# A change to a kernel

A Trainium2 kernel in raw Bass. Each change is traced through the code before it is run; then its result is given, and at the end why.

## The inputs

From the reference program:

~~~python
kernel_name = 'mk_vit_tower_d4_tok_img768_r4_236d19'
~~~

The reference program's inputs, by name, type and shape:

~~~text
x: float32 [16, 3, 96, 96]
L0_tok_W: float32 [768, 192]
L0_tok_b: float32 [192]
L0_attn_w_qkv: float32 [576, 192]
L0_attn_b_qkv: float32 [576]
L0_attn_w_proj: float32 [192, 192]
L0_attn_b_proj: float32 [192]
L0_ffn_w_gate: float32 [192, 16]
L0_ffn_expert_bias: float32 [16]
L0_ffn_wg: float32 [16, 192, 384]
L0_ffn_wu: float32 [16, 192, 384]
L0_ffn_wd: float32 [16, 384, 192]
L0_ffn_swg: float32 [192, 384]
L0_ffn_swu: float32 [192, 384]
L0_ffn_swd: float32 [384, 192]
L1_attn_Wq: float32 [192, 192]
L1_attn_bq: float32 [192]
L1_attn_Wk: float32 [192, 192]
L1_attn_bk: float32 [192]
L1_attn_Wv: float32 [192, 192]
L1_attn_bv: float32 [192]
L1_ffn_wq: float32 [192, 192]
L1_ffn_bq: float32 [192]
L1_ffn_wk: float32 [192, 192]
L1_ffn_bk: float32 [192]
L1_ffn_wv: float32 [192, 192]
L1_ffn_bv: float32 [192]
L1_ffn_wo: float32 [192, 192]
L1_ffn_bo: float32 [192]
L1_ffn_ln1_g: float32 [192]
L1_ffn_ln1_b: float32 [192]
L1_ffn_ln2_g: float32 [192]
L1_ffn_ln2_b: float32 [192]
L1_ffn_fc1_w: float32 [768, 192]
L1_ffn_fc1_b: float32 [768]
L1_ffn_fc2_w: float32 [192, 768]
L1_ffn_fc2_b: float32 [192]
L1_ffn_r_ln_g: float32 [192]
L1_ffn_r_ln_b: float32 [192]
L1_ffn_r_in_w: float32 [128, 192]
L1_ffn_r_in_b: float32 [128]
L1_ffn_r_o1_w: float32 [128, 256]
L1_ffn_r_o1_b: float32 [128]
L1_ffn_r_o2_w: float32 [64, 128]
L1_ffn_r_o2_b: float32 [64]
L1_ffn_r_o3_w: float32 [4, 64]
L1_ffn_r_o3_b: float32 [4]
L1_ffn_lra_down: float32 [3, 64, 192]
L1_ffn_lra_up: float32 [3, 192, 64]
L2_attn_A: float32 [192, 16]
L2_attn_W_delta: float32 [192, 192]
L2_attn_delta_bias: float32 [192]
L2_attn_W_B: float32 [3072, 192]
L2_attn_W_C: float32 [3072, 192]
L2_ffn_Wg: float32 [128, 192]
L2_ffn_e_bias: float32 [128]
L2_ffn_W_gate_up: float32 [128, 192, 928]
L2_ffn_W_down: float32 [128, 464, 192]
L2_ffn_Wsg: float32 [192, 928]
L2_ffn_Wsu: float32 [192, 928]
L2_ffn_Wsd: float32 [928, 192]
L3_attn_W_qkv: float32 [192, 576]
L3_attn_b_qkv: float32 [576]
L3_attn_W_proj: float32 [192, 192]
L3_attn_b_proj: float32 [192]
L3_ffn_gate_w: float32 [192, 16]
L3_ffn_gate_b: float32 [16]
L3_ffn_fc1_w: float32 [16, 192, 384]
L3_ffn_fc1_b: float32 [16, 384]
L3_ffn_ln_w: float32 [16, 384]
L3_ffn_ln_b: float32 [16, 384]
L3_ffn_fc2_w: float32 [16, 384, 192]
L3_ffn_fc2_b: float32 [16, 192]
~~~

## The kernel

This version passes the check below. Parts that the changes do not touch are left out, as marked.

~~~python
from contextlib import ExitStack
import numpy as np
import concourse.bass as bass
from concourse import mybir
F32 = mybir.dt.float32
F32R = mybir.dt.float32r
U32 = mybir.dt.uint32
BF16 = mybir.dt.bfloat16
ALU = mybir.AluOpType
ACT = mybir.ActivationFunctionType
AX = mybir.AxisListType
IMAGES, SEQ, DIM = 16, 36, 192
TOKENS = IMAGES * SEQ
Q = 96
HALF = TOKENS // 2
# ... lines 16 to 18 left out
TILE = 96
TILES = TOKENS // TILE
HEADS, HEAD_DIM = 12, 16
# ... lines 22 to 26 left out
BRIDGE = 2
STEP = 4
ZEROS = 6
SETS = 2
EPS = 1e-5
R = 128
# ... lines 33 to 39 stand in the diff
    _m["groups"] = -(-_steps // (SETS * _m["group"]))
    _m["blocks"] = STEP * (SETS * _m["group"] * _m["groups"] + 1)
MAX_BLOCKS = max(_m["blocks"] for _m in MOE.values())
SPARE = 8 * TILE * (TILES + 1)
GROUPS = {
    "const": [("ident", 128, 128), ("ones", 128, 128), ("mean192", 128, 256), ("before", 128, 128), ("upto", 128, 128),
# ... lines 46 to 56 left out
            ("rin", 128, 2 * 128), ("rinb", 128, 1), ("ro1", 128, 2 * 128), ("ro1b", 128, 1),
            ("ro2", 128, 64), ("ro2b", 64, 1), ("ro3", 64, 4), ("ro3b", 128, 4),
            ("ldown", 128, 2 * DIM), ("lup01", 128, 256), ("lup2", 64, 256)],
# ... lines 60 to 66 stand in the diff
    def __init__(self, nc, ctx, dram):
        self.nc, self.dram, self.of_layer = nc, dram, []
        self.h, self.xn = (ctx.enter_context(nc.sbuf_tensor(x, [128, 2, TOKENS], F32)) for x in ("h", "xn"))
        self.psum = ctx.enter_context(nc.psum_tensor("bank", [128, 8 * 512], F32))
        self.bank = [self.psum[:, 512 * i:512 * i + 512] for i in range(8)]
        self.loaded = {g: ctx.enter_context(nc.semaphore(f"loaded_{g}")) for g in GROUPS}
# ... lines 73 to 76 left out
        self.p, self.full, self.packed = {}, {}, {}
# ... lines 78 to 86 left out
        self.rows_bf = {k: ctx.enter_context(nc.sbuf_tensor(f"rows_bf{k}", [128, R, k], BF16))
                        for k in (2, 4, 6)}
        self.iota_bf = ctx.enter_context(nc.sbuf_tensor("iota_bf", [128, MAX_BLOCKS], BF16))
        self.x_rows = {k: nc.dram_tensor(f"x_rows_{k}", [TILE * (TILES + 1), 256 + m["experts"]], F32, kind="Internal").ap()
                       for k, m in MOE.items()}
        self.y_rows = {k: nc.dram_tensor(f"y_rows_{k}", [SPARE + R * m["blocks"], DIM], F32, kind="Internal").ap()
                       for k, m in MOE.items()}
        self.shifts = nc.dram_tensor("shifts", [16, DIM], F32, kind="Internal").ap()
        self.fc2_b = ctx.enter_context(nc.sbuf_tensor("fc2_b", [16, DIM], F32))
        self.shared_in = {k: ctx.enter_context(nc.semaphore(f"shared_in_{k}")) for k in ("L0", "L2")}
# ... lines 97 to 101 left out
    def sem(self, name):
        s = self.nc.alloc_semaphore(name)
        self.of_layer.append(s)
        return s
    def load_table(self, func):
        at = self.table_loads
        self.table_loads += 1
        self.nc.scalar.activation(self.unread[:, at:at + 1], self.p["ones"][:, 0:1], func)
# ... lines 110 to 113 left out
def cols(ap, n):
    return ap.rearrange("p (n m) -> p n m", n=n)
def spread(ap, axis, n):
    a = ap.unsqueeze(axis)
    shape = list(a.shape)
    shape[axis] = n
    return a.broadcast_to(shape)
def half_of(u):
    return slice(64 * (u % 2), 64 * (u % 2) + 64)
# ... lines 123 to 126 left out
        mm = pe.matmul(out[half_of(u), :], by_feature[:, 128:DIM], moving, start=True, stop=True)
# ... lines 128 to 130 left out
    def link(ins):
        count[0] += 1
        ins.then_inc(sem, 1)
        eng.wait_ge(sem, count[0])
    return link
def load_all(T):
    nc = T.nc
    with ExitStack() as ctx:
# ... lines 139 to 145 left out
        def _(sp):
# ... lines 147 to 155 left out
            rows = T.y_rows["L2"][8 * TILE:SPARE, :].rearrange("(i p k) d -> p i k d", p=TILE, k=8)
# ... lines 157 to 163 left out
            dve.tensor_copy(T.ones_bf[:, :], T.p["ones"])
            dve.tensor_copy(T.before_bf[:, :], T.p["before"])
# ... lines 166 to 179 left out
        def _(act):
            for u in range(4):
                m, s = u // 2, HALF * (u % 2)
                act.wait_ge(products, u + 1)
                act.activation(T.h[:, m, s:s + HALF], T.bank[u][:, 0:HALF], ACT.Identity,
                               bias=T.p["tokb"][:, m:m + 1])
def wake(T, bank, n):
    for _ in range(n):
        T.nc.tensor.matmul(bank[:, :], T.p["ones"], T.packed["const"][:, 0:512], start=True, stop=True)
def layer_norm(T, name, x, out, meanwhile=None, on_pool=None, affine=(), func=None, again=None):
    nc = T.nc
    HT, mean = TILES // 2, cols(T.p["mean192"], 2)
    with ExitStack() as ctx:
        xc = ctx.enter_context(nc.sbuf_tensor(f"{name}_xc", [128, 2, TOKENS], F32))
        sq = ctx.enter_context(nc.sbuf_tensor(f"{name}_sq", [128, 2, TOKENS], F32))
        sd = ctx.enter_context(nc.sbuf_tensor(f"{name}_sd", [TILE, TILES], F32))
        inv = ctx.enter_context(nc.sbuf_tensor(f"{name}_inv", [TILE, TILES], F32))
# ... lines 197 to 205 left out
        centred = T.sem(f"{name}_centred")
        squared = T.sem(f"{name}_squared")
        variances = T.sem(f"{name}_variances")
        deviations = T.sem(f"{name}_deviations")
        inverted = T.sem(f"{name}_inverted")
# ... lines 211 to 311 left out
def linear(T, name, outs, terms, lhsT, rhs, by_act=None, by_dve=None, size=Q, after=None, on_pool=None, planes=False, bridge=0):
# ... lines 313 to 370 left out
def values_by_token(T, name, x, w, v, group, bias=None, clear=None):
# ... lines 372 to 407 left out
def wide_attention(T, name, qk, v, softmax_scale, linear_scale, take, size=Q):
    nc = T.nc
    per = PAIRS // 2
    with ExitStack() as ctx:
        sm = ctx.enter_context(nc.sbuf_tensor(f"{name}_sm", [PAIR, PAIRS, PAIR], F32))
        probs_t = ctx.enter_context(nc.sbuf_tensor(f"{name}_pt", [PAIR, PAIRS, PAIR], F32))
        mx = ctx.enter_context(nc.sbuf_tensor(f"{name}_mx", [PAIR, PAIRS], F32))
        total = ctx.enter_context(nc.sbuf_tensor(f"{name}_total", [PAIR, PAIRS], F32))
        sem = lambda what: T.sem(f"{name}_{what}")
# ... lines 417 to 489 left out
def head_attention(T, name, qk, wide, v, vb, att, sparse, also=None):
# ... lines 491 to 497 left out
        def sb(what, shape, dt=F32):
            return ctx.enter_context(nc.sbuf_tensor(f"{name}_{what}", shape, dt))
        sem = lambda what: T.sem(f"{name}_{what}")
# ... lines 501 to 671 left out
    RING = 9
    def __init__(self, T, ctx):
        nc, self.T, self.E, self.C = T.nc, T, MOE["L3"]["experts"], MOE["L3"]["chunks"]
        self.I = MOE["L3"]["width"]
        self.w = [ctx.enter_context(nc.sbuf_tensor(f"sw_w{j}", [128, self.C * DIM], F32)) for j in range(self.RING)]
        self.cols = [ctx.enter_context(nc.sbuf_tensor(f"sw_cols{j}", [128, self.C * 48], F32)) for j in range(self.RING)]
        self.shift = ctx.enter_context(nc.sbuf_tensor("sw_shift", [64, DIM], F32))
        self.loaded = [T.sem(f"sw_loaded{j}") for j in range(self.RING)]
        self.summed, self.shift_in, self.stored = (T.sem(f"sw_{x}") for x in ("summed", "shift_in", "stored"))
    def load(self, sp, first, end):
        for e in range(first, end):
            j = e % self.RING
            if e >= self.RING:
                sp.wait_ge(self.summed, e - self.RING + 1)
            sp.dma_start(self.w[j][:, :], self.T.dram["L3w2"][e, :, 0:self.C * DIM]).then_inc(self.loaded[j], 16)
            sp.dma_start(self.cols[j][:, :], self.T.dram["L3cols"][e, :, :]).then_inc(self.loaded[j], 16)
# ... lines 688 to 704 left out
        dve.tensor_tensor(self.T.fc2_b[:, :], self.T.p["L3b2"], bank[0:16, 0:DIM], ALU.add)
def head_projections(T, name, x, w, wv, qk, qkb, v, wide, router=None, extra=None):
    nc = T.nc
    VU, RING = IMAGES // 2, 4
    ring = T.bank[2:6]
    with ExitStack() as ctx:
        sem = lambda what: T.sem(f"{name}_{what}")
# ... lines 712 to 831 left out
    def __init__(self, T, ctx, y, yr, xa, bits):
        sb = lambda what, shape: ctx.enter_context(T.nc.sbuf_tensor(f"b1_{what}", shape, F32))
        self.T, self.y, self.yr, self.xa, self.bits = T, y, yr, xa, bits
        self.e, self.gb, self.h1 = (sb(x, [128, TOKENS]) for x in ("e", "gb", "h1"))
        self.h2, self.g, self.lg = sb("h2", [64, TOKENS]), sb("g", [128, IMAGES]), sb("lg", [128, 2, TOKENS])
        (self.xa_in, self.e_made, self.e_in, self.g_in, self.gb_in, self.h1_made, self.h1_in, self.h2_made, self.h2_in,
         self.logits_made, self.lg_in, self.chosen) = map(
            lambda x: T.sem(f"b1_{x}"), ("xa_in", "e_made", "e_in", "g_in", "gb_in", "h1_made", "h1_in", "h2_made", "h2_in",
                                         "logits_made", "lg_in", "chosen"))
        self.logit_bank = T.bank[0], T.bank[1], T.bank[6], T.bank[7]
# ... lines 842 to 897 left out
        for i, bank in enumerate(self.logit_bank):
# ... lines 899 to 919 left out
def biased(T, out, bias, func=ACT.Identity):
# ... lines 921 to 936 left out
        w2 = cols(p["l0proj"], 2)
# ... lines 938 to 950 left out
def layer1_block(T):
    nc, p = T.nc, T.p
    with ExitStack() as outer:
# ... lines 954 to 956 left out
        bits = outer.enter_context(nc.sbuf_tensor("b1_bits", [128, 2, TOKENS], F32))
        sel = outer.enter_context(nc.sbuf_tensor("b1_sel", [128, 2, TOKENS], F32))
        inv = outer.enter_context(nc.sbuf_tensor("b1_inv", [128, 2, TOKENS], F32))
        xa = outer.enter_context(nc.sbuf_tensor("b1_xa", [128, 2, TOKENS], F32))
        with ExitStack() as ctx:
            def sb(what, shape):
                return ctx.enter_context(nc.sbuf_tensor(f"b1_{what}", shape, F32))
# ... lines 964 to 981 left out
            def sb(what, shape):
                return ctx.enter_context(nc.sbuf_tensor(f"b1_{what}", shape, F32))
# ... lines 984 to 1003 left out
            def sb(what, shape):
                return ctx.enter_context(nc.sbuf_tensor(f"b1_{what}", shape, F32))
# ... lines 1006 to 1026 left out
        def sb(what, shape, dt=F32):
            return ctx.enter_context(nc.sbuf_tensor(f"ssm_{what}", shape, dt))
        sem = lambda what: T.sem(f"ssm_{what}")
# ... lines 1030 to 1041 left out
        loaded = [sem(f"loaded{i}") for i in range(NW)]
# ... lines 1043 to 1195 left out
class Experts:
    def __init__(self, T, key, ctx):
        nc, m = T.nc, MOE[key]
        self.T, self.key, self.ctx = T, key, ctx
        self.E, self.K, self.B, self.C = m["experts"], m["pairs"], m["blocks"], m["chunks"]
        self.I, self.group, self.groups = m["width"], m["group"], m["groups"]
# ... lines 1202 to 1207 left out
        self.rows_in = [self.sb(f"rows_in{s}", [R, STEP], U32) for s in range(SETS)]
        self.norm = self.sb("norm", [TILE, TILES])
        self.w1 = [self.sb(f"w1_{j}", [128, self.W1]) for j in range(STEP)]
        self.w2 = [self.sb(f"w2_{j}", [128, self.W2]) for j in range(STEP)]
        self.shift = [self.sb(f"shift{j}", [128, DIM]) for j in range(STEP if key == "L3" else 0)]
        self.xr = [self.sb(f"xr{j}", [R, 256 + self.E]) for j in range(SETS * STEP)]
        self.loaded = [T.sem(f"{key}_loaded{j}") for j in range(SETS * STEP)]
        self.gathered = [T.sem(f"{key}_gathered{j}") for j in range(SETS * STEP)]
        self.idx_in = T.sem(f"{key}_idx_in")
    def sb(self, what, shape, dt=F32):
        return self.ctx.enter_context(self.T.nc.sbuf_tensor(f"{self.key}_{what}", shape, dt))
    def load(self, sp, b, j):
        e = sp.value_load(self.plan[0:1, bass.ds(b, 1)], min_val=0, max_val=self.E - 1)
        sp.dma_start(self.w1[j][:, :], self.w1_d[bass.ds(e, 1), :, :].rearrange("e p n -> (e p) n")).then_inc(self.loaded[j], 16)
        sp.dma_start(self.w2[j][:, :], self.w2_d[bass.ds(e, 1), :, :].rearrange("e p n -> (e p) n")).then_inc(self.loaded[j], 16)
        if self.shift:
            sp.dma_start(self.shift[j][:, :], self.T.shifts[bass.ds(e, 1), :].broadcast_to([128, DIM])).then_inc(self.loaded[j], 16)
    def gather(self, pool, j):
        at = self.rows_in[j // STEP][:, j % STEP:j % STEP + 1]
        pool.indirect_dma_start(self.xr[j][:, :], None, self.x_rows[:, :], bass.IndirectOffsetOnAxis(ap=at, axis=0))\
            .then_inc(self.gathered[j], 16)
class Shared:
    HID, RING = 6, 4
    def __init__(self, T, key, ctx):
        nc, m = T.nc, MOE[key]
        sb = lambda what, shape: ctx.enter_context(nc.sbuf_tensor(f"{key}_{what}", shape, F32))
        self.T, self.C = T, m["chunks"] * (2 if key == "L2" else 1)
        self.N = m["width"] // m["chunks"]
        if key == "L0":
            self.s1 = sb("s1", [128, T.dram["L0s1"].shape[1]])[:, :]
            self.s2 = sb("s2", [128, T.dram["L0s2"].shape[1]])[:, :]
        else:
            self.s1, self.s2 = T.shared_L2
        self.w1, self.w2 = cols(self.s1, 2), cols(self.s2[0:self.N, 0:self.C * 256], self.C)
        self.weights_in = T.shared_in[key]
        self.hid, self.up = sb("s_hid", [self.N, self.HID, HALF]), sb("s_up", [self.N, self.C, HALF])
        self.made, self.out, self.hidden, self.down, self.in_h = (T.sem(f"{key}_s_{x}") for x in ("made", "out", "hidden", "down", "in_h"))
    def first(self, pe, s, bank, start, end):
        for f in range(start // 2, end // 2):
            for c in range(2):
                for part in range(2):
# ... lines 1249 to 1252 left out
                    lanes = half_of(u) if c else slice(0, 128)
# ... lines 1254 to 1264 left out
    def take(self, act, s, bank):
        if s:
            act.wait_ge(self.down, 2)
        for u in range(2 * self.C):
# ... lines 1269 to 1271 left out
            if u % 2 == 0:
                if v >= self.HID:
                    act.wait_ge(self.hidden, v - self.HID + 1)
                act.activation(self.hid[:, v % self.HID, :], got, ACT.Silu).then_inc(self.out, 1)
            else:
                act.copy(self.up[:, u // 2, :], got).then_inc(self.out, 1)
    def products(self, eng, s, start, end):
        for f in range(start, end):
            v = self.C * s + f
            eng.wait_ge(self.out, 2 * v + 2)
            eng.tensor_tensor(self.up[:, f, :], self.hid[:, v % self.HID, :], self.up[:, f, :], ALU.mult).then_inc(self.hidden, 1)
    def add(self, dve, s, bank):
        for mo in range(2):
            at = slice(HALF * s, HALF * s + HALF)
# ... lines 1286 to 1291 stand in the diff
        T, key = X.T, X.key
        self.X, self.T, self.K = X, T, X.K
        sb = lambda what, shape: ctx.enter_context(T.nc.sbuf_tensor(f"{key}_{what}", shape, F32))
        self.got = space[0:TILE, 0:TILES * X.K * DIM].rearrange("p (i k d) -> p i k d", i=TILES, k=X.K)
        self.acc = sb("acc", [TILE, TILES, DIM]) if key == "L0" else cols(T.packed["L1a"][0:TILE, 0:TILES * DIM], TILES)
        self.summed_y = cols(T.packed["tok"][0:TILE, 0:TILES * DIM], TILES)
        self.all_stored = T.sem(f"{key}_all_stored")
        self.fetched = [T.sem(f"{key}_fetched{i}") for i in range(2)]
        self.added, self.scaled, self.turned, self.step = (T.sem(f"{key}_{x}") for x in ("added", "y_scaled", "y_turned", "sum_step"))
        self.h_turned, self.out_made, self.out_stored = (T.sem(f"{key}_{x}") for x in ("h_turned", "out_made", "out_stored"))
    def sp(self, sp):
        rows = self.X.y_rows[8 * TILE:SPARE, :].rearrange("(i p k) d -> p i k d", p=TILE, k=8)
        sp.wait_ge(self.all_stored, 1)
        for half in range(2):
            at = slice(TILES // 2 * half, TILES // 2 * half + TILES // 2)
            sp.dma_start(self.got[:, at, :, :], rows[:, at, 0:self.K, :]).then_inc(self.fetched[half], 16)
        if not self.X.shared:
            out = self.T.dram["out"].rearrange("(i p) d -> p i d", p=TILE)
            for half in range(2):
                at = slice(TILES // 2 * half, TILES // 2 * half + TILES // 2)
                sp.wait_ge(self.out_made, TILES // 2 * (half + 1))
                sp.dma_start(out[:, at, :], self.summed_y[:, at, :]).then_inc(self.out_stored, 16)
            sp.wait_ge(self.out_stored, 32)
    def dve(self, dve):
        T, K, got, acc, HT = self.T, self.K, self.got, self.acc, TILES // 2
# ... lines 1317 to 1339 stand in the diff
        self.X.shared.add(dve, 1, 4)
        dve.wait_ge(self.X.shared.in_h, 4)
        for half in range(2):
            for c in range(2):
                at = slice(HALF * half, HALF * half + HALF)
                dve.wait_ge(self.turned, 2 * half + c + 1)
# ... lines 1346 to 1353 left out
    def pe(self, pe):
        T, HT = self.T, TILES // 2
# ... lines 1356 to 1367 left out
        for half in range(2):
            for c in range(2):
                for j in range(HT):
                    pe.wait_ge(self.scaled, HT * half + j + 1)
                    mm = into_plane(pe, c, T.bank[2 * half + c][:, TILE * j:TILE * j + TILE], self.summed_y[:, HT * half + j, :],
                                    T.p["ident"][0:TILE, 0:TILE])
                mm.then_inc(self.turned, 1)
        wake(T, T.bank[7], BRIDGE)
def experts(T, key):
# ... lines 1377 to 1387 stand in the diff
def route(X):
    T, key = X.T, X.key
    nc, p = T.nc, T.p
# ... lines 1391 to 1396 stand in the diff
        sem = lambda what: T.sem(f"{key}_{what}")
        xrow = sb("xrow", [TILE, TILES, 256 + E])
        value = xrow[:, :, 256:256 + E]
        choice, marked, left = (sb(x, [TILE, TILES, E]) for x in ("choice", "marked", "left"))
        best = sb("best", [TILE, TILES, 8])
        mask = sb("mask", [TILE, TILES, E], BF16)
        keep = sb("keep", [TILE, TILES, E]) if CAP < TOKENS else mask
        slot, slot8 = sb("slot", [TILE, TILES, E]), sb("slot8", [TILE, TILES, 8])
        slot_u, pos_u = sb("slot_u", [TILE, TILES, 8], U32), sb("pos_u", [TILE, TILES, 8], U32)
# ... lines 1406 to 1412 stand in the diff
        picked = sb("picked", [TILE, TILES, E])
        stat = sb("stat", [TILE, TILES])
        if not shared:
            b2_of = sb("b2_of", [E, TOKENS])
        (logits_made, x_turned, xt_in, valued, chosen, lowered, masked, counted, located, kept, blocks_known, ends_made,
         started, compared, planned, plan_known, paired, pairs_used, indexed, table_known, x_stored, step,
         b2_made, picks, picks_turned, picks_in) = map(
            sem, ("logits_made", "x_turned", "xt_in", "valued", "chosen", "lowered", "masked", "counted", "located", "kept",
# ... lines 1421 to 1433 left out
        def _(pe):
# ... lines 1435 to 1466 left out
            for g in range(2):
                at = T.bank[g][0:TILE, 0:HT * E]
                pe.matmul(at, T.before_bf[0:TILE, 0:TILE], mask[:, HT * g:HT * g + HT, :], start=True, stop=False)
                for i in range(HT * g + HT - 1):
                    first = max(i + 1, HT * g) - HT * g
# ... lines 1472 to 1489 left out
            pe.matmul(T.bank[2][0:1, 8:8 + B], p["ones"][0:E, 0:1], past[:, :], start=True, stop=True).then_inc(planned, 1)
            if shared:
# ... lines 1492 to 1498 stand in the diff
                    mm = pe.matmul(T.bank[3][0:R, 0:B], at_row[i % 2][:, :, k], at_block[i % 2][:, k, :],
                                   start=(i == 0 and k == 0), stop=(i == TILES - 1 and k == K - 1))
# ... lines 1501 to 1522 stand in the diff
                for g in range(2):
                    act.wait_ge(logits_made, g + 1)
                    act.activation(value[:, HT * g:HT * g + HT, :], cols(T.bank[g][0:TILE, 0:HT * E], HT), ACT.Sigmoid)\
                        .then_inc(valued, 1)
            for u in range(TILES // 2):
                act.wait_ge(x_turned, u + 1)
# ... lines 1529 to 1543 stand in the diff
                shared.products(pool, 0, 0, shared.C - late)
            pool.wait_ge(table_known, 1)
            pool.tensor_copy(X.rows_in[0][:, :], X.idx[:, 0:STEP, 0]).then_inc(X.idx_in, 1)
            pool.wait_ge(X.idx_in, 1)
            pool.wait_ge(x_stored, 16)
# ... lines 1549 to 1558 stand in the diff
                    dve.wait_ge(valued, g + 1)
                    ins = dve.tensor_tensor(choice[:, at, :], value[:, at, :], spread(gate_bias, 1, HT), ALU.add)
                else:
                    dve.wait_ge(logits_made, g + 1)
                    ins = dve.tensor_tensor(choice[:, at, :], cols(T.bank[g][0:TILE, 0:HT * E], HT), spread(gate_bias, 1, HT), ALU.add)
# ... lines 1564 to 1566 left out
            for i in range(TILES):
                ins = dve.max(best[:, i, :], choice[:, i, :])
            link(ins)
            if key != "L2":
                dve.tensor_tensor(marked[:, :, :], choice[:, :, :], best[:, :, 0:1].broadcast_to([TILE, TILES, E]), ALU.subtract)\
                    .then_inc(lowered, 1)
            top = MOE[key]["top"]
            link(dve.memset(best[:, :, top:8], 3.0e38))
# ... lines 1575 to 1592 stand in the diff
                                   ALU.is_gt))
            dve.tensor_reduce(nblk[:, :], over[:, :], AX.X, ALU.add).then_inc(blocks_known, 1)
            if CAP < TOKENS:
                for g in range(2):
                    at = slice(HT * g, HT * g + HT)
                    dve.wait_ge(located, g + 1)
                    dve.scalar_tensor_tensor(keep[:, at, :], cols(T.bank[g][0:TILE, 0:HT * E], HT), float(CAP), mask[:, at, :],
                                             ALU.is_lt, ALU.mult).then_inc(kept, 1)
# ... lines 1601 to 1605 left out
            for g in range(2):
                at = slice(HT * g, HT * g + HT)
                dve.wait_ge(started, g + 1)
                ins = dve.scalar_tensor_tensor(slot[:, at, :], cols(T.bank[g][0:TILE, 0:HT * E], HT), float(R), keep[:, at, :],
                                               ALU.add, ALU.mult)
                link(ins)
            for i in range(TILES):
                ins = dve.max(slot8[:, i, :], slot[:, i, :])
# ... lines 1614 to 1618 left out
            link(dve.tensor_copy(pos[:, :, :], pos_u[:, :, :]))
            link(dve.tensor_tensor(base[:, :, :], slot8[:, :, :], pos[:, :, :], ALU.subtract))
            vtok = cols(p["vtok"], TILES)
# ... lines 1622 to 1628 stand in the diff
                ins.then_inc(paired, 1)
            dve.wait_ge(pairs_used, TILES)
            got = T.bank[3][0:R, 0:B]
# ... lines 1632 to 1635 left out
            dve.scalar_tensor_tensor(X.idx[:, :, 0], tile[:, :], TILE / R, lane[:, :], ALU.mult, ALU.add).then_inc(table_known, 1)
            dve.wait_ge(table_known, 1)
# ... lines 1638 to 1644 left out
            if key != "L3":
                link(dve.tensor_tensor(picked[:, :, :], value[:, :, :], mask[:, :, :], ALU.mult))
                link(dve.tensor_reduce(stat[:, :], picked[:, :, :], AX.X, ALU.add))
                if key == "L2":
# ... lines 1649 to 1657 stand in the diff
                for u in range(4):
                    mo, s = u // 2, u % 2
                    at = slice(HALF * s, HALF * s + HALF)
                    dve.wait_ge(b2_made, u + 1)
                    dve.tensor_tensor(T.h[:, mo, at], T.h[:, mo, at], T.bank[4 + u][:, 0:HALF], ALU.add)
def run_blocks(X):
    T, key = X.T, X.key
    nc, p = T.nc, T.p
    B, I, C, N, E, group = X.B, X.I, X.C, X.N, X.E, X.group
    BUFS = SETS * STEP
    gate_bank, up_bank = (T.bank[0], T.bank[2]), (T.bank[1], T.bank[3])
    turn_bank, down_bank = (T.bank[4], T.bank[5]), (T.bank[6], T.bank[7])
    with ExitStack() as ctx:
        def sb(what, shape, n=STEP):
            return [ctx.enter_context(nc.sbuf_tensor(f"{key}_{what}{j}", shape, F32)) for j in range(n)]
        sem = lambda what: T.sem(f"{key}_{what}")
        more = sb("more", [128, STEP * (X.W1 + X.W2)], 1)[0]
        more1, more2 = cols(more[:, 0:STEP * X.W1], STEP), cols(more[:, STEP * X.W1:STEP * (X.W1 + X.W2)], STEP)
        w1, w2 = X.w1 + [more1[:, j, :] for j in range(STEP)], X.w2 + [more2[:, j, :] for j in range(STEP)]
        X.w1, X.w2 = w1, w2
        xr = X.xr
        xt, hid, act_out, y = sb("xtb", [128, 2, R]), sb("hid", [N, C, R]), sb("act", [N, C, R]), sb("yb", [R, DIM], BUFS)
        rows_out = [ctx.enter_context(nc.sbuf_tensor(f"{key}_rows_out{h}", [R, STEP], U32)) for h in range(SETS)]
        first = sb("first", [1, SETS], 1)[0]
        stored = [sem(f"stored{h}") for h in range(SETS)]
        turned, xt_in, gate, up, acted, hidden, down, y_in, out_known, noted = map(
# ... lines 1684 to 1750 left out
        def _(pe):
            pe.sem_inc(y_in, STEP)
            turn(pe, 0, 1, 0)
            def step(r, q, s):
                def upwards(j):
# ... lines 1756 to 1763 left out
                    for f in range(C):
                        at = 2 * I + N * f
                        for a, made in ((0, gate), (1, up)):
                            half = slice(64 * a, 64 * a + 64)
# ... lines 1768 to 1771 left out
                def downwards(j):
                    pe.wait_ge(hidden, q * STEP + j + 1)
                    pe.wait_ge(y_in, q * STEP + j + STEP - 1)
                    wd = cols(w2[s + j][0:N, 0:C * DIM], C)
                    for f in range(C):
                        mm = pe.matmul(down_bank[j % 2][0:R, 0:DIM], act_out[j][:, f, :], wd[:, f, :], start=(f == 0), stop=(f == C - 1))
                    mm.then_inc(down, 1)
# ... lines 1779 to 1826 left out
def run_normed_blocks(X):
    T, key = X.T, X.key
    nc, p = T.nc, T.p
    B, I, C, N, E, group = X.B, X.I, X.C, X.N, X.E, X.group
    BUFS = SETS * STEP
    up_bank, turn_bank, down_bank = (T.bank[0], T.bank[1]), (T.bank[2], T.bank[3]), T.bank[4:8]
    with ExitStack() as ctx:
        def sb(what, shape, n=STEP):
            return [ctx.enter_context(nc.sbuf_tensor(f"{key}_{what}{j}", shape, F32)) for j in range(n)]
        sem = lambda what: T.sem(f"{key}_{what}")
        more = sb("more", [128, STEP * (X.W1 + X.W2)], 1)[0]
        more1, more2 = cols(more[:, 0:STEP * X.W1], STEP), cols(more[:, STEP * X.W1:STEP * (X.W1 + X.W2)], STEP)
        w1, w2 = X.w1 + [more1[:, j, :] for j in range(STEP)], X.w2 + [more2[:, j, :] for j in range(STEP)]
        X.w1, X.w2 = w1, w2
        shift = X.shift = X.shift + sb("shiftb_", [128, DIM])
        xr = X.xr
        xt, hid, square, y = sb("xtb", [128, 2, R]), sb("hid", [N, C, R]), sb("square", [N, C, R]), sb("yb", [R, DIM], BUFS)
        centred = sb("centred", [N, C, DIM + 1])
        stat, gate_in = sb("stats", [R, 2, STEP], 1)[0], sb("gate_in", [R, STEP], 1)[0]
        sum_sq, lifted, var, inv, factor, power = (sb(x, [R, STEP], 1)[0]
                                                   for x in ("sum_sq", "lifted", "var", "inv", "factor", "power"))
        rows_out = [ctx.enter_context(nc.sbuf_tensor(f"{key}_rows_out{h}", [R, STEP], U32)) for h in range(SETS)]
        first = sb("first", [1, SETS], 1)[0]
# ... lines 1850 to 1898 left out
                def invert(pair):
                    two = slice(2 * pair, 2 * pair + 2)
                    pool.wait_ge(variances, q * 2 + pair + 1)
                    pool.sem_inc(noted, 1)
                    pool.tensor_tensor(inv[:, two], var[:, two], power[:, two], ALU.pow).then_inc(inverted, 1)
# ... lines 1904 to 1947 left out
                def downwards(j):
                    pe.wait_ge(y_in, q * STEP + j + 1)
                    pe.wait_ge(acted, q * STEP + j + 1)
                    pe.wait_ge(weights_made, q * STEP + j + 1)
                    for f in range(C):
                        pe.matmul(down_bank[j][0:R, 0:DIM + 1], hid[j][:, f, :], centred[j][:, f, :],
                                  start=(f == 0), stop=False)
                    pe.wait_ge(squares_made, q * STEP + j + 1)
                    for f in range(C):
                        mm = pe.matmul(down_bank[j][0:R, DIM + 1:DIM + 2], square[j][:, f, :], p["ones"][:, 0:1],
                                       start=False, stop=(f == C - 1))
                    mm.then_inc(down, 1)
# ... lines 1960 to 2010 left out
                def centre(j):
                    dve.wait_ge(X.loaded[s + j], r * 48 + 48)
                    dve.wait_ge(down, q * STEP + j + 1)
                    for f in range(C):
                        gain = C * DIM + f
                        ins = dve.scalar_tensor_tensor(centred[j][:, f, 0:DIM], w2[s + j][:, DIM * f:DIM * f + DIM],
                                                       w2[s + j][:, gain:gain + 1], shift[s + j][:, :], ALU.mult, ALU.subtract)
                    ins.then_inc(weights_made, 1)
# ... lines 2019 to 2021 left out
                def deviate(pair):
                    two, n = slice(2 * pair, 2 * pair + 2), 2 * q + pair
                    dve.wait_ge(stats_in, 2 * n + 2)
                    dve.tensor_tensor(sum_sq[:, two], stat[:, 0, two], stat[:, 0, two], ALU.mult).then_inc(square_sums, 1)
                    dve.tensor_scalar(lifted[:, two], stat[:, 1, two], 1.0 / I, EPS, ALU.mult, ALU.add).then_inc(lifted_made, 1)
                    dve.wait_ge(square_sums, n + 1)
                    dve.wait_ge(lifted_made, n + 1)
                    dve.scalar_tensor_tensor(var[:, two], sum_sq[:, two], -1.0 / (I * I), lifted[:, two], ALU.mult, ALU.add)\
                        .then_inc(variances, 1)
# ... lines 2031 to 2057 left out
        def sb(what, shape):
            return ctx.enter_context(nc.sbuf_tensor(f"a3_{what}", shape, F32))
# ... lines 2060 to 2122 left out
def planes(w):
    return np.concatenate([w[:128], np.concatenate([w[128:], w[128:]])], axis=1)
def plane_cols(w):
    return np.concatenate([w, w[:, 128:]], axis=1)
def plane_vec(*bs):
    return np.concatenate([planes(b[:, None]) for b in bs], axis=1)
def chunks(w, n):
# ... lines 2130 to 2157 left out
def layout(x):
    in_pairs = np.arange(DIM).reshape(2, 2, 3, HEAD_DIM).transpose(0, 2, 1, 3).reshape(-1)
    def rows(b, n):
        return np.broadcast_to(b.reshape(1, -1), (n, b.size))
# ... lines 2162 to 2181 left out
    j, k = np.arange(128), np.arange(128)[:, None]
    f.update(sD=planes(x["L2_attn_W_delta"].T[:, wide_and_rest]), sDb=x["L2_attn_delta_bias"][wide_and_rest].reshape(2, 128).T,
             sA=A[at_d, at_n].T,
# ... lines 2185 to 2191 stand in the diff
        at = 0
        for name, parts, n in items:
            t[0:parts, at:at + n] = f[name]
            at += n
    im = x["x"].reshape(IMAGES, 3, 6, 16, 6, 16).transpose(1, 3, 5, 0, 2, 4).reshape(PATCH_K, 128, TOKENS)
# ... lines 2197 to 2200 left out
    def first(w):
# ... lines 2202 to 2220 left out
    bias = np.zeros((16, 128 - Q, 2 * 384), np.float32)
# ... lines 2222 to 2231 left out
def kernel(**inputs):
# ... lines 2233 to 2236 left out
    dram = {k: nc.dram_tensor(f"in_{k}", a.shape, F32, kind="ExternalInput").ap() for k, a in arrays.items()}
    dram["out"] = nc.dram_tensor("out_h", (TOKENS, DIM), F32, kind="ExternalOutput").ap()
# ... lines 2239 to 2241 left out
~~~

## The check

Each version is built for the chip and then run in the instruction-level simulator with its race detector on. The run must end, and the outputs must be finite and agree with the reference within bounds. A version can fail by a data race, a semaphore race, a deadlock, NaN or inf, wrong values, a read of memory that it has not written, or a refusal by the build. The simulator fills memory that was never written with NaN and refuses most reads of bytes that still belong to an earlier tile.

## Change 1, to the kernel above

~~~diff
--- before.py
+++ after.py
@@ -33,7 +33,7 @@
 MOE = {
     "L0": dict(experts=16, top=2, pairs=2, cap=TOKENS, width=384, chunks=3, group=3, between=(2, 0, 2, 2), by_tile=(0,)),
     "L2": dict(experts=128, top=6, pairs=6, cap=192, width=464, chunks=4, group=4, between=(6, 0, 2, 2), by_tile=(0, 2)),
-    "L3": dict(experts=16, top=3, pairs=4, cap=TOKENS, width=384, chunks=3, group=5),
+    "L3": dict(experts=16, top=3, pairs=3, cap=TOKENS, width=384, chunks=3, group=4),
 }
 for _m in MOE.values():
     _steps = -(-((TOKENS * _m["pairs"] + _m["experts"] * (R - 1)) // R) // STEP)
@@ -60,7 +60,8 @@
     "L2a": [("sD", 128, 2 * 256), ("sDb", 128, 2), ("sA", 128, SCAN_TILES),
             ("restsum", 128, 128), ("L2gate", 128, 256), ("L2gateb", TILE, 128)],
     "L3a": [("aq", 128, 2 * 256), ("ak", 128, 2 * 256), ("av", 128, 2 * DIM), ("aqkb", 128, 4), ("avb", Q, 2), ("aproj", Q, 2 * 256), ("aprojb", 128, 2),
-            ("L3gate", 128, 32), ("L3gateb", TILE, 16), ("L3b2", 16, DIM)],
+            ("L3gate", 128, 32), ("L3gateb", TILE, 16), ("L3b2", 16, DIM),
+            ("c1", 128, 2 * 384), ("c1b", 128, 3)],
 }
 WIDTHS = {g: sum(n for _, _, n in items) for g, items in GROUPS.items()}
 class Tower:
@@ -1286,6 +1287,89 @@
             dve.wait_ge(self.down, 2 * s + mo + 1)
             dve.tensor_tensor(self.T.h[:, mo, at], self.T.h[:, mo, at], self.T.bank[bank + mo][:, 0:HALF], ALU.add)\
                 .then_inc(self.in_h, 1)
+class Common:
+    RING = 4
+    def __init__(self, T, ctx):
+        sb = lambda what, shape: ctx.enter_context(T.nc.sbuf_tensor(f"c_{what}", shape, F32))
+        self.T, self.C, self.I = T, MOE["L3"]["chunks"], MOE["L3"]["width"]
+        self.w1 = cols(T.full["c1"], 2)
+        self.w2, self.shift = sb("w2", [128, T.dram["L3w2"].shape[2]]), sb("shift", [128, DIM])
+        self.centred = sb("centred", [128, self.C, DIM + 1])
+        self.hid, self.square = sb("hid", [128, self.C, TOKENS]), sb("square", [128, self.C, TOKENS])
+        self.stat, self.rows = sb("stat", [TILE, TILES, 2]), sb("rows", [TILE, TILES, DIM])
+        self.sum_sq, self.lifted, self.var, self.inv, self.power = (sb(x, [TILE, TILES])
+                                                                    for x in ("sum_sq", "lifted", "var", "inv", "power"))
+        (self.loaded, self.ones_set, self.weights_made, self.made, self.acted, self.squared, self.down, self.stats_in, self.sums,
+         self.variances, self.power_set, self.inverted, self.rows_in) = map(
+            lambda x: T.sem(f"c_{x}"), ("loaded", "ones_set", "weights_made", "made", "acted", "squared", "down", "stats_in", "sums",
+                                        "variances", "power_set", "inverted", "rows_in"))
+    def half(self, s):
+        return slice(TILES // 2 * s, TILES // 2 * s + TILES // 2)
+    def load(self, sp):
+        sp.dma_start(self.w2[:, :], self.T.dram["L3w2"][0, :, :]).then_inc(self.loaded, 16)
+        sp.dma_start(self.shift[:, :], self.T.shifts[0:1, :].broadcast_to([128, DIM])).then_inc(self.loaded, 16)
+    def centre(self, dve):
+        dve.memset(self.centred[:, :, DIM:DIM + 1], 1.0).then_inc(self.ones_set, 1)
+        dve.wait_ge(self.loaded, 32)
+        for f in range(self.C):
+            gain = self.C * DIM + f
+            ins = dve.scalar_tensor_tensor(self.centred[:, f, 0:DIM], self.w2[:, DIM * f:DIM * f + DIM], self.w2[:, gain:gain + 1],
+                                           self.shift[:, :], ALU.mult, ALU.subtract)
+        ins.then_inc(self.weights_made, 1)
+    def up(self, pe, first):
+        for c in range(2):
+            for u in (first, first + 1):
+                s, f = u // self.C, u % self.C
+                if c == 0 and u >= self.RING:
+                    pe.wait_ge(self.acted, u - self.RING + 1)
+                lanes = half_of(u) if c else slice(0, 128)
+                mm = pe.matmul(self.T.bank[4 + u % self.RING][:, 0:HALF], self.w1[lanes, c, 128 * f:128 * f + 128],
+                               self.T.xn[lanes, c, HALF * s:HALF * s + HALF], start=(c == 0), stop=(c == 1))
+                if c:
+                    mm.then_inc(self.made, 1)
+    def gelus(self, act):
+        for u in range(2 * self.C):
+            s, f = u // self.C, u % self.C
+            hid, square = (x[:, f, HALF * s:HALF * s + HALF] for x in (self.hid, self.square))
+            act.wait_ge(self.made, u + 1)
+            act.activation(hid, self.T.bank[4 + u % self.RING][:, 0:HALF], ACT.Gelu, bias=self.T.p["c1b"][:, f:f + 1])\
+                .then_inc(self.acted, 1)
+            act.wait_ge(self.acted, u + 1)
+            act.activation(square, hid, ACT.Square).then_inc(self.squared, 1)
+    def out(self, i):
+        return self.T.bank[i // 2][0:TILE, (DIM + 2) * (i % 2):(DIM + 2) * (i % 2) + DIM + 2]
+    def downwards(self, pe, i):
+        pe.wait_ge(self.weights_made, 1)
+        pe.wait_ge(self.acted, self.C * (i // (TILES // 2) + 1))
+        at = slice(TILE * i, TILE * i + TILE)
+        for f in range(self.C):
+            pe.matmul(self.out(i)[:, 0:DIM + 1], self.hid[:, f, at], self.centred[:, f, :], start=(f == 0), stop=False)
+        pe.wait_ge(self.squared, self.C * (i // (TILES // 2) + 1))
+        for f in range(self.C):
+            mm = pe.matmul(self.out(i)[:, DIM + 1:DIM + 2], self.square[:, f, at], self.T.p["ones"][:, 0:1],
+                           start=False, stop=(f == self.C - 1))
+        mm.then_inc(self.down, 1)
+    def deviate(self, dve, s):
+        at = self.half(s)
+        dve.wait_ge(self.down, TILES // 2 * (s + 1))
+        for i in range(at.start, at.stop):
+            ins = dve.tensor_copy(self.stat[:, i, :], self.out(i)[:, DIM:DIM + 2])
+        ins.then_inc(self.stats_in, 1)
+        dve.wait_ge(self.stats_in, s + 1)
+        dve.tensor_tensor(self.sum_sq[:, at], self.stat[:, at, 0], self.stat[:, at, 0], ALU.mult).then_inc(self.sums, 1)
+        dve.tensor_scalar(self.lifted[:, at], self.stat[:, at, 1], 1.0 / self.I, EPS, ALU.mult, ALU.add).then_inc(self.sums, 1)
+        dve.wait_ge(self.sums, 2 * s + 2)
+        dve.scalar_tensor_tensor(self.var[:, at], self.sum_sq[:, at], -1.0 / (self.I * self.I), self.lifted[:, at], ALU.mult, ALU.add)\
+            .then_inc(self.variances, 1)
+    def invert(self, pool, s):
+        at = self.half(s)
+        pool.wait_ge(self.power_set, 1)
+        pool.wait_ge(self.variances, s + 1)
+        pool.tensor_tensor(self.inv[:, at], self.var[:, at], self.power[:, at], ALU.pow).then_inc(self.inverted, 1)
+    def keep_rows(self, act, s):
+        act.wait_ge(self.inverted, s + 1)
+        for i in range(self.half(s).start, self.half(s).stop):
+            act.activation(self.rows[:, i, :], self.out(i)[:, 0:DIM], ACT.Copy, scale=self.inv[:, i:i + 1]).then_inc(self.rows_in, 1)
 class Tail:
     OUT_BANK = 0, 1, 3
     def __init__(self, X, ctx, space):
@@ -1317,23 +1401,28 @@
         link = chained(dve, self.step)
         if self.X.shared:
             self.X.shared.products(dve, 1, 0, self.X.shared.C)
+        else:
+            rows = self.X.common.rows
+            for u in range(TILES // 2):
+                two = slice(2 * u, 2 * u + 2)
+                dve.wait_ge(self.h_turned, u + 1)
+                ins = dve.tensor_tensor(rows[:, two, :], rows[:, two, :], cols(T.bank[self.OUT_BANK[u]][0:TILE, 0:2 * DIM], 2), ALU.add)
+            link(ins)
         for half in range(2):
             at = slice(HT * half, HT * half + HT)
             dve.wait_ge(self.fetched[half], 16)
-            if K > 2:
+            if K == 6:
                 n = K // 2
                 link(dve.tensor_tensor(got[:, at, 0:n, :], got[:, at, 0:n, :], got[:, at, n:K, :], ALU.add))
             ins = dve.tensor_tensor(acc[:, at, :], got[:, at, 0, :], got[:, at, 1, :], ALU.add)
-            if K == 6:
+            if K > 2:
                 link(ins)
                 ins = dve.tensor_tensor(acc[:, at, :], acc[:, at, :], got[:, at, 2, :], ALU.add)
             ins.then_inc(self.added, 1)
             if not self.X.shared:
                 dve.wait_ge(self.added, half + 1)
                 for i in range(HT * half, HT * half + HT):
-                    dve.wait_ge(self.h_turned, i // 2 + 1)
-                    h_rows = T.bank[self.OUT_BANK[i // 2]][0:TILE, DIM * (i % 2):DIM * (i % 2) + DIM]
-                    dve.scalar_tensor_tensor(self.summed_y[:, i, :], acc[:, i, :], self.X.norm[:, i:i + 1], h_rows, ALU.mult, ALU.add)\
+                    dve.scalar_tensor_tensor(self.summed_y[:, i, :], acc[:, i, :], self.X.norm[:, i:i + 1], rows[:, i, :], ALU.mult, ALU.add)\
                         .then_inc(self.out_made, 1)
         if not self.X.shared:
             return
@@ -1377,11 +1466,14 @@
     with ExitStack() as ctx:
         X = Experts(T, key, ctx)
         X.shared = shared = None if key == "L3" else Shared(T, key, ctx)
+        X.common = Common(T, ctx) if key == "L3" else None
         def meanwhile(sp):
             if key == "L0":
                 sp.dma_start(shared.s1, T.dram["L0s1"]).then_inc(T.shared_in[key], 16)
                 sp.dma_start(shared.s2, T.dram["L0s2"]).then_inc(T.shared_in[key], 16)
             sp.wait_ge(T.loaded[f"{key}a"], 16)
+            if X.common:
+                X.common.load(sp)
         layer_norm(T, f"{key}f_ln", T.h, T.xn, meanwhile, func=ACT.Sigmoid if key == "L2" else ACT.Exp)
         route(X)
         (run_normed_blocks if key == "L3" else run_blocks)(X)
@@ -1391,6 +1483,7 @@
     E, K, B, CAP = X.E, X.K, X.B, MOE[key]["cap"]
     HT, shared = TILES // 2, X.shared
     late = 1 if key == "L2" else 0
+    common, KP = X.common, K + K % 2
     with ExitStack() as ctx:
         def sb(what, shape, dt=F32):
             return ctx.enter_context(nc.sbuf_tensor(f"{key}_{what}", shape, dt))
@@ -1406,7 +1499,7 @@
         pos, base = sb("pos", [TILE, TILES, 8], BF16), sb("base", [TILE, TILES, 8])
         over, nblk, ends = sb("over", [E, 5]), sb("nblk", [E, 1]), sb("ends", [E, 1])
         past = sb("past", [E, B])
-        at_row = [sb(f"at_row{i}", [TILE, R, K], BF16) for i in range(2)]
+        at_row = [sb(f"at_row{i}", [TILE, R, KP], BF16) for i in range(2)]
         at_block = [sb(f"at_block{i}", [TILE, K, B], BF16) for i in range(2)]
         code, spare, y_row = sb("code", [R, B]), sb("spare", [R, B]), sb("y_row", [R, B])
         lane, tile, pair = (sb(x, [R, B], U32) for x in ("lane", "tile", "pair"))
@@ -1492,7 +1585,6 @@
                 shared_units(between[3])
             else:
                 pe.wait_ge(xt_in, TILES // 2)
-                wake(T, T.bank[7], BRIDGE // 2)
             for i in range(TILES):
                 pe.wait_ge(paired, i + 1)
                 for k in range(K):
@@ -1501,22 +1593,28 @@
                 mm.then_inc(pairs_used, 1)
                 if shared:
                     shared_units(by_tile[i % len(by_tile)])
-                else:
-                    wake(T, T.bank[7], BRIDGE // 2)
+                elif i < common.C:
+                    common.up(pe, 2 * i)
+                elif i == TILES - 1:
+                    common.downwards(pe, 0)
             if shared:
                 shared_units(2 * shared.C)
                 shared.second(pe, 0, 4)
             else:
+                common.downwards(pe, 1)
+                common.downwards(pe, 2)
                 pe.wait_ge(picks, 1)
+                pe.wait_ge(common.acted, 2 * common.C)
                 for i in range(TILES):
                     mm = pe.transpose(T.bank[4 + i // HT][0:E, TILE * (i % HT):TILE * (i % HT) + TILE], picked[:, i, :],
                                       p["ident"][0:TILE, 0:TILE])
                 mm.then_inc(picks_turned, 1)
+                for i in range(TILES // 2, TILES):
+                    common.downwards(pe, i)
                 pe.wait_ge(picks_in, 2)
                 for u in range(4):
                     mo, s = u // 2, u % 2
                     into_plane(pe, mo, T.bank[4 + u][:, 0:HALF], T.fc2_b, b2_of[:, HALF * s:HALF * s + HALF]).then_inc(b2_made, 1)
-                wake(T, T.bank[3], BRIDGE)
         @block.scalar
         def _(act):
             if key == "L2":
@@ -1529,15 +1627,17 @@
                 act.copy(xrow[:, 2 * u:2 * u + 2, 0:256], cols(T.bank[5 + u][0:TILE, :], 2)).then_inc(xt_in, 1)
             if key != "L2":
                 act.wait_ge(lowered, 1)
-                first = 1 if key == "L3" else 0
-                act.activation(value[:, :, first:E], marked[:, :, first:E], ACT.Exp).then_inc(valued, 1)
+                act.activation(value[:, :, :], marked[:, :, :], ACT.Exp).then_inc(valued, 1)
             if shared:
                 shared.take(act, 0, 4)
             else:
+                T.load_table(ACT.Gelu)
+                common.gelus(act)
                 act.wait_ge(picks_turned, 1)
                 for s in range(2):
                     act.copy(b2_of[:, HALF * s:HALF * s + HALF], T.bank[4 + s][0:E, 0:HALF]).then_inc(picks_in, 1)
-                T.load_table(ACT.Gelu)
+                for s in range(2):
+                    common.keep_rows(act, s)
         @block.gpsimd
         def _(pool):
             if shared:
@@ -1549,10 +1649,16 @@
             pool.wait_ge(T.zeroed, 16 * (len(MOE) + TILES))
             for j in range(STEP):
                 X.gather(pool, j)
+            if common:
+                pool.memset(common.power[:, :], -0.5).then_inc(common.power_set, 1)
+                for s in range(2):
+                    common.invert(pool, s)
         @block.vector
         def _(dve):
             link = chained(dve, step)
             gate_bias = p[f"{key}gateb"]
+            if common:
+                common.centre(dve)
             for g in range(2):
                 at = slice(HT * g, HT * g + HT)
                 if key == "L2":
@@ -1575,18 +1681,10 @@
             for i in range(TILES):
                 ins = dve.match_replace(left[:, i, :], best[:, i, :], choice[:, i, :], -3.0e38)
             link(ins)
-            ins = dve.tensor_tensor(mask[:, :, :], left[:, :, :], choice[:, :, :], ALU.not_equal)
-            if key == "L3":
-                link(ins)
-                ins = dve.memset(mask[:, :, 0:1], 1.0)
-            ins.then_inc(masked, 1)
+            dve.tensor_tensor(mask[:, :, :], left[:, :, :], choice[:, :, :], ALU.not_equal).then_inc(masked, 1)
             dve.wait_ge(masked, 1)
             if key != "L2":
                 dve.wait_ge(valued, 1)
-            if key == "L3":
-                link(dve.tensor_reduce(stat[:, :], value[:, :, 1:E], AX.X, ALU.add))
-                dve.tensor_copy(value[:, :, 0], stat[:, :]).then_inc(valued, 1)
-            elif key == "L0":
                 dve.sem_inc(valued, 1)
             dve.wait_ge(counted, 1)
             link(dve.tensor_tensor(over[:, :], T.bank[2][0:E, 0:1].broadcast_to([E, 5]), p[f"levels{'_cap' if CAP < TOKENS else ''}"][0:E, :],
@@ -1622,7 +1720,7 @@
             for i in range(TILES):
                 if i >= 2:
                     dve.wait_ge(pairs_used, i - 1)
-                dve.tensor_tensor(at_row[i % 2][:, :, :], T.rows_bf[K][0:TILE, :, :], spread(pos[:, i, 0:K], 1, R), ALU.is_equal)
+                dve.tensor_tensor(at_row[i % 2][:, :, :], T.rows_bf[KP][0:TILE, :, :], spread(pos[:, i, 0:KP], 1, R), ALU.is_equal)
                 for k in range(K):
                     ins = dve.tensor_scalar(at_block[i % 2][:, k, :], T.iota_bf[0:TILE, 0:B], base[:, i, k:k + 1],
                                             vtok[:, i, k:k + 1], ALU.is_equal, ALU.mult)
@@ -1649,9 +1747,13 @@
                     link(dve.tensor_scalar(stat[:, :], stat[:, :], 1e-20, 0.4, ALU.add, ALU.mult))
                 dve.reciprocal(X.norm[:, :], stat[:, :])
             else:
+                link(dve.tensor_reduce(stat[:, :], value[:, :, :], AX.X, ALU.add))
                 link(dve.reciprocal(X.norm[:, :], stat[:, :]))
                 link(dve.tensor_tensor(picked[:, :, :], value[:, :, :], mask[:, :, :], ALU.mult))
-                dve.tensor_tensor(picked[:, :, :], picked[:, :, :], spread(X.norm[:, :], 2, E), ALU.mult).then_inc(picks, 1)
+                link(dve.tensor_tensor(picked[:, :, :], picked[:, :, :], spread(X.norm[:, :], 2, E), ALU.mult))
+                dve.memset(picked[:, :, 0:1], 1.0).then_inc(picks, 1)
+                for s in range(2):
+                    common.deviate(dve, s)
             if shared:
                 shared.add(dve, 0, 4)
             else:
@@ -2185,7 +2287,8 @@
              restsum=k % 64 == j % 64, L2gate=planes(x["L2_ffn_Wg"].T), L2gateb=rows(x["L2_ffn_e_bias"], TILE),
              aq=planes(by_threes(aw[:, 0])), ak=planes(by_threes(aw[:, 1])), av=planes(aw[:, 2][:, in_pairs]),
              aqkb=by_threes(ab[:2]).reshape(4, 128).T, avb=vec(ab[2][in_pairs]), aproj=fm(plane_cols(x["L3_attn_W_proj"][in_pairs])),
-             aprojb=plane_vec(x["L3_attn_b_proj"]), L3gate=planes(x["L3_ffn_gate_w"]), L3gateb=rows(x["L3_ffn_gate_b"], TILE), L3b2=x["L3_ffn_fc2_b"])
+             aprojb=plane_vec(x["L3_attn_b_proj"]), L3gate=planes(x["L3_ffn_gate_w"]), L3gateb=rows(x["L3_ffn_gate_b"], TILE), L3b2=x["L3_ffn_fc2_b"],
+             c1=planes(x["L3_ffn_fc1_w"][0]), c1b=x["L3_ffn_fc1_b"][0].reshape(3, 128).T)
     out = {}
     for g, items in GROUPS.items():
         t = out[g] = np.zeros((128, WIDTHS[g]), np.float32)
~~~

### Trace

1. Hunks in order.
 - MOE L3: pairs 4→3, group 5→4. GROUPS adds `c1`, `c1b`.
 - `Common`: new SBUF buffers and semaphores; banks 4–7 for `up`, banks 0–2 for `out`.
 - `Tail.dve`: adds the h rows into `rows`; the sum handles K=3.
 - `experts`: creates `Common`; SP loads `w2` and `shift` in the layer norm.
 - `route`: `KP`, `at_row` width, PE calls to `up` and `downwards`, ACT `gelus` and `keep_rows`, Pool `invert`, DVE `centre` and `deviate`; expert 0 leaves mask and value; `picked` column 0 becomes 1.
 - `layout`: fills `c1`, `c1b`.

2. Counts. L3: 576·3 + 16·127 = 3760, //128 = 29 blocks, 8 steps; groups = ceil(8/8) = 1; blocks = 4·(8+1) = 36, which covers 29. L2 still sets `MAX_BLOCKS` (164). `SPARE` holds 8 rows per token, so `0:K` with K=3 fits. The plan fits at columns 8..43 of bank 2.

3. Odd K. `KP` = 3+1 = 4, and `rows_bf` exists for 2, 4, 6. `pos[:, i, 0:4]` lies in an 8-wide tile written whole by the copy from `pos_u`. Only k = 0..2 of `at_row` reaches the matmul. The Tail sum for K=3 adds got 0 and 1, links, then adds got 2. This closes.

4. Does removing expert 0 break the semaphore `valued`? Formerly ACT gave 1 and DVE gave 1 through the copy. Now ACT gives 1 and `dve.sem_inc(valued, 1)` runs for every key but L2, so the total stays 2. `value` is whole after `Exp` over all E columns. The old mask took top 3 plus a forced column 0 for exactly 4 pairs, so column 0 must already lose the top-3 contest; its bias line is not printed. `picked` column 0 is set to 1 after a linked multiply, which gives the common expert's bias with weight one.

5. `up`. Called with first = 0, 2, 4, giving units 0..5 in banks 4,5,6,7,4,5. PE has passed `xt_in >= 3`, so ACT has left banks 5–7. Unit 4 waits `acted >= 1`, unit 5 waits `acted >= 2`; each increment comes from the Gelu that read the bank. Transposes into banks 4 and 5 wait `acted >= 6`. Biases 128·f match. No cycle: `gelus` needs `made`, PE needs the first three `paired` for it, and the printed DVE lines before those do not need `gelus`.

6. `downwards` flags. f=0 has start=True on columns 0..192, clearing the bank's bits; f=1,2 add. Column 193 begins with start=False onto a clear bit, so it overwrites, then adds. The Trainium skill's PSUM page says the start clears bits over the bank and not data, so out(1) starting after out(0) is finished keeps out(0). Columns reach 388 of 512. Does PE see the ones column? `weights_made` hangs on the last of the DVE instructions behind the memset, in the same strict queue, and the block code relies on such a last increment over three writes.

7. Banks of `out(i)`: i=0,1 in bank 0; i=2,3 in bank 1; i=4,5 in bank 2. The halves are 0..2 and 3..5, so bank 1 belongs to both. PE makes 0, 1, 2 before `picks`, then six transposes, then:
 `for i in range(TILES // 2, TILES): common.downwards(pe, i)`
 `downwards(3)` waits `weights_made >= 1`, `acted >= 6`, `squared >= 6`. None of these says that a reader of out(2) has finished.

8. Readers of out(2). DVE increments `picks` and then runs `deviate(0)`, waiting `down >= 3`, already reached; its third copy reads bank 1 columns 192..193 of tile 2. PE needs only `picks >= 1` before its transposes and `downwards(3)`, which writes bank 1 columns 194..387. Is there an edge from `stats_in` or `variances` back to PE? PE waits on neither. Six transposes usually give DVE time for three tiny copies, but that is timing, not order.

9. ACT. After `picks_turned`, ACT makes two copies of 288 columns, then `keep_rows(0)` waits `inverted >= 1` and reads out(0), out(1), out(2) in turn. PE goes from the same `picks_turned` straight to `downwards(3)`: three fp32 matmuls of 193 columns and three of one column, all into bank 1, same partitions 0..95. ACT's read of out(2) in bank 1 is ordered with that write by nothing: PE's `picks_in` wait stands after `downwards(5)`, and `picks_in` is raised before `keep_rows`. Likewise, `deviate(1)` on DVE reads out(3) in bank 1 after `down >= 6` while ACT may be reading out(2). The PSUM page of the Trainium skill says two engines on one bank and quadrant at once collide, disjoint columns and read with read included. The bytes are disjoint, so only a bank rule sees it.

10. Other banks: out(4), out(5) in bank 2 come after `picks`; the reader of the plan in bank 2 is in lines left out. Banks 0 and 1 had their last slot reads before `paired`. `b2_made` in 4..7 follows `picks_in` and all Gelus.

11. Loads. `Common.load` reads `T.shifts` in the layer norm, earlier than the printed expert loads; its writer and the wait on `stored` are left out. `centre` waits `loaded >= 32` for both DMAs. `power` is written and awaited on Pool. `rows` is written by ACT in route and read in the Tail. Growth is near 27 KiB per partition; the total cannot be formed.

12. Weighing: counts, flags, semaphores and the expert-0 change hold together on the printed lines. The fault found is bank 1, shared by halves 0 and 1, with PE writing tile 3 while DVE and ACT may read tile 2. It depends on whether the check treats unordered same-bank accesses at disjoint columns as a conflict, and a PSUM bank conflict is listed among races. The forecast is a data race on bank 1, with a pass as the alternative.

Verdict before the run: it fails with a data race (chance of passing: 40 in 100).

### Result

The version failed with a data race.

~~~text
PsumBankConflict: PSUM bank conflict (core 0): DVE READ(bank) and the earlier PE WRITE(bank) both use PSUM bank 1, partitions 0-31, and nothing orders them: the earlier instruction is PE instruction #3191 and engine DVE is only synchronized with PE instructions through #3179.
Prior Instruction I-8374 :  PE Matmult out=[dt.float32@bank_set+899:[[4096, 96], [1, 1]]] in=[dt.float32@par_const_set+128:[[1593, 128], [1, 1]], dt.float32@c_square_set+1440:[[1728, 128], [1, 96]]] start_tensor_calc=False stop_tensor_calc=True tile_size=(128, 128) tile_position=(0, 0)  update:S[c_down]++1
Current Instruction I-8595 : DVE TensorCopy out=[dt.float32@c_stat_set+4:[[12, 96], [1, 2]]] in=[dt.float32@bank_set+704:[[4096, 96], [1, 2]]]  update:S[c_stats_in]++1
~~~

## Trying a fix

Steps 7 and 8 found this. PE's prior write at element 899 is column 387 of bank 1, the last column of `out(3)`; DVE's read at 704 is column 192, the statistics of `out(2)`. The repair gives each half its own banks: 0 and 1, then 2 and 3. This also covers step 9's ACT pairs.

~~~diff
--- before.py
+++ after.py
@@ -1338,5 +1338,5 @@
             act.activation(square, hid, ACT.Square).then_inc(self.squared, 1)
     def out(self, i):
-        return self.T.bank[i // 2][0:TILE, (DIM + 2) * (i % 2):(DIM + 2) * (i % 2) + DIM + 2]
+        return self.T.bank[(i + 1) // 2][0:TILE, (DIM + 2) * (i % 2):(DIM + 2) * (i % 2) + DIM + 2]
     def downwards(self, pe, i):
         pe.wait_ge(self.weights_made, 1)
~~~

Tiles 0 to 5 now use banks 0, 1, 1, 2, 2, 3, at most 388 columns each. While PE writes the second half, DVE and ACT read only banks 0 and 1; `keep_rows(0)` and `deviate(1)` are apart too. Bank 3 is new here: its printed reader `got` precedes `picks`, and `downwards(5)` follows it. What remains is a left-out reader of bank 2 or 3, a missing order before the block loop, or a later numerical fault. A pass is likely. Chance of passing: 82 in 100.

The patched version passed the check.

The run confirms that the new bank index in `out` suffices for this check; the patched version was not run on a chip. It cures the fault, adds no wait and keeps PE's second half free to overlap the first half's readers, at the price of bank 3 as well. A PE wait for those readers before `downwards(3)` would be the other place.

The forecast's "DVE and ACT read only banks 0 and 1" is false: after `picks_turned`, ACT may also be copying banks 4 and 5 into `b2_of`.

## Why change 1 failed

The bytes of the two accesses differ, so the bank rule decides. It comes from the message and from the PSUM page of the Trainium skill: two engines may not use one bank and quadrant at once, disjoint columns included. Before the change, the printed PE lines after `picks` wrote only banks 4 to 7 and, in `wake`, bank 3, and the printed `route` lines that DVE and ACT ran after `picks` read only banks 4 to 7.

A chip can be harmed too: the page measures a collision error and wrong reads for such a pair. Whether the two overlap in time there was not run.

The trace in hindsight. Step 8 decided it: it named the DVE copy of tile 2 in `deviate(0)` against PE's `downwards(3)` in bank 1. Its "PE needs only `picks >= 1`" leaves out `pe.wait_ge(common.acted, 2 * common.C)`, and nothing printed makes `down >= 3` "already reached" when DVE comes to that wait; neither slip changes the pair.

Step 4 says of column 0 "its bias line is not printed": the gate's bias, `L3gateb=rows(x["L3_ffn_gate_b"], TILE)`, is printed, but the line that makes column 0 lose the top-3 contest is left out.

Step 12 says that a PSUM bank conflict "is listed among races"; the printed list of the check has no such entry, and only the result shows that it counts as a data race. The result settles step 12's doubt: the check does count disjoint columns of one bank. Step 9's two further conflicts, ACT reading tile 2 against PE's tile 3 and against `deviate(1)`, were not reported; the patched version has neither, since tiles 2 and 3 no longer share a bank. Steps 4, 10 and 11 rested partly on left-out lines.

To carry over. When results are packed several to a PSUM bank and consumed in halves, check whether any bank holds tiles of both halves and, if so, whether every two accesses to it by different engines in one quadrant are ordered, reads with reads included.
